# Rework of the kernel's closing stretch: the schedule of the last batch, the engine split once the score passes have ended, and the final half-chunk's tail

A Trainium2 kernel in Tile, reviewed for correctness before it was run.

## The reference

~~~python
import numpy as np
import jax
import jax.numpy as jnp
def _softmax(x, axis=-1):
    return jax.nn.softmax(x, axis=axis)
def _gelu(x):
    return jax.nn.gelu(x, approximate=True)
def _silu(x):
    return jax.nn.silu(x)
def _sigmoid(x):
    return jax.nn.sigmoid(x)
def _layernorm(x, axis=-1, eps=1e-05):
    m = jnp.mean(x, axis=axis, keepdims=True)
    v = jnp.var(x, axis=axis, keepdims=True)
    return (x - m) / jnp.sqrt(v + eps)
def _scatter_add(tgt, idx, src, axis=0):
    return tgt.at[idx].add(src)
def _segment_sum(src, seg, n):
    return jax.ops.segment_sum(src, seg, n)
kernel_name = 'mk_adaln_d1_jaxref_r4_ba4b26'
def setup_inputs(seed: int=0):
    np.random.seed(seed)
    _w = jnp.asarray
    def _L0_attn_setup():
        import jax, jax.numpy as jnp
        import numpy as np
        NUM_HEADS = 16
        key = jax.random.key(seed)
        k1, k2, k3, k4 = jax.random.split(key, 4)
        B, N, D = (4, 512, 256)
        inputs = jax.random.normal(k1, (B, N, D), dtype=jnp.float32)
        w_in = jax.random.normal(k2, (3 * D, D), dtype=jnp.float32) * D ** (-0.5)
        w_out = jax.random.normal(k3, (D, D), dtype=jnp.float32) * D ** (-0.5)
        b_out = jax.random.normal(k4, (D,), dtype=jnp.float32) * 0.02
        return {'inputs': inputs, 'w_in': w_in, 'w_out': w_out, 'b_out': b_out}
    _L0_attn_in = _L0_attn_setup()
    def _L0_ffn_setup():
        import jax, jax.numpy as jnp
        import numpy as np
        DIM = 256
        def _reference_tuple_inner(x, W_r, W_k, W_v, mu_r, mu_k):
            B, T, C = x.shape
            x_prev = jnp.concatenate([jnp.zeros((B, 1, C), x.dtype), x[:, :-1, :]], axis=1)
            xr = mu_r * x + (1.0 - mu_r) * x_prev
            xk = mu_k * x + (1.0 - mu_k) * x_prev
            r = jax.nn.sigmoid(jnp.einsum('btc,dc->btd', xr, W_r))
            k = jnp.einsum('btc,dc->btd', xk, W_k)
            k_act = jnp.square(jax.nn.relu(k))
            out = r * jnp.einsum('btc,dc->btd', k_act, W_v)
            new_state = x[:, -1, :]
            return (out, new_state)
        key = jax.random.key(seed)
        ks = jax.random.split(key, 6)
        B, T, C = (8, 512, DIM)
        x = jax.random.normal(ks[0], (B, T, C), dtype=jnp.float32)
        s = 1.0 / np.sqrt(C)
        W_r = jax.random.uniform(ks[1], (C, C), jnp.float32, -s, s)
        W_k = jax.random.uniform(ks[2], (C, C), jnp.float32, -s, s)
        W_v = jax.random.uniform(ks[3], (C, C), jnp.float32, -s, s)
        mu_r = jax.random.uniform(ks[4], (C,), jnp.float32)
        mu_k = jax.random.uniform(ks[5], (C,), jnp.float32)
        return {'x': x, 'W_r': W_r, 'W_k': W_k, 'W_v': W_v, 'mu_r': mu_r, 'mu_k': mu_k}
    _L0_ffn_in = _L0_ffn_setup()
    _L0_c = _w((lambda *s: np.random.randn(*s).astype(np.float32) * 0.05)(8, 256))
    _L0_wmod = _w((lambda *s: np.random.randn(*s).astype(np.float32) * 0.05)(256, 6 * 256) * 256 ** (-0.5))
    _d = {'L0_attn_inputs': _L0_attn_in['inputs'], 'L0_attn_w_in': _L0_attn_in['w_in'], 'L0_attn_w_out': _L0_attn_in['w_out'], 'L0_attn_b_out': _L0_attn_in['b_out'], 'L0_ffn_W_r': _L0_ffn_in['W_r'], 'L0_ffn_W_k': _L0_ffn_in['W_k'], 'L0_ffn_W_v': _L0_ffn_in['W_v'], 'L0_ffn_mu_r': _L0_ffn_in['mu_r'], 'L0_ffn_mu_k': _L0_ffn_in['mu_k'], 'L0_c': _L0_c, 'L0_wmod': _L0_wmod}
    _x0 = _d['L0_attn_inputs']
    _d['L0_attn_inputs'] = jax.random.normal(jax.random.fold_in(jax.random.key(seed), 1), (8, 1024, 256), dtype=_x0.dtype)
    del _x0
    return _d
def reference(L0_attn_inputs, L0_attn_w_in, L0_attn_w_out, L0_attn_b_out, L0_ffn_W_r, L0_ffn_W_k, L0_ffn_W_v, L0_ffn_mu_r, L0_ffn_mu_k, L0_c, L0_wmod):
    def _L0_attn_ref(inputs, w_in, w_out, b_out):
        import jax, jax.numpy as jnp
        import numpy as np
        NUM_HEADS = 16
        B, N, D = inputs.shape
        H = NUM_HEADS
        Hd = D // H
        qkv = jnp.einsum('bnd,ed->bne', inputs, w_in)
        q, k, v = jnp.split(qkv, 3, axis=-1)
        q = q.reshape(B, N, H, Hd).transpose(0, 2, 1, 3)
        k = k.reshape(B, N, H, Hd).transpose(0, 2, 1, 3)
        v = v.reshape(B, N, H, Hd).transpose(0, 2, 1, 3)
        scores = jnp.einsum('bhqd,bhkd->bhqk', q, k) * Hd ** (-0.5)
        causal = jnp.triu(jnp.ones((N, N), dtype=bool), k=1)
        scores = jnp.where(causal, -jnp.inf, scores)
        attn = jax.nn.softmax(scores, axis=-1)
        out = jnp.einsum('bhqk,bhkd->bhqd', attn, v)
        out = out.transpose(0, 2, 1, 3).reshape(B, N, D)
        return jnp.einsum('bnd,ed->bne', out, w_out) + b_out
    def _L0_ffn_ref(x, W_r, W_k, W_v, mu_r, mu_k):
        import jax, jax.numpy as jnp
        import numpy as np
        DIM = 256
        def _reference_tuple_inner(x, W_r, W_k, W_v, mu_r, mu_k):
            B, T, C = x.shape
            x_prev = jnp.concatenate([jnp.zeros((B, 1, C), x.dtype), x[:, :-1, :]], axis=1)
            xr = mu_r * x + (1.0 - mu_r) * x_prev
            xk = mu_k * x + (1.0 - mu_k) * x_prev
            r = jax.nn.sigmoid(jnp.einsum('btc,dc->btd', xr, W_r))
            k = jnp.einsum('btc,dc->btd', xk, W_k)
            k_act = jnp.square(jax.nn.relu(k))
            out = r * jnp.einsum('btc,dc->btd', k_act, W_v)
            new_state = x[:, -1, :]
            return (out, new_state)
        return _reference_tuple_inner(x, W_r, W_k, W_v, mu_r, mu_k)[0]
    x = L0_attn_inputs
    mod = (_silu(L0_c) @ L0_wmod).reshape(L0_c.shape[0], 6, 1, -1)
    sa, ca, ga, sb, cb, gb = (mod[:, 0], mod[:, 1], mod[:, 2], mod[:, 3], mod[:, 4], mod[:, 5])
    ga = (2 * (ga >= 0) - 1) * jnp.maximum(jnp.abs(ga), 0.25)
    gb = (2 * (gb >= 0) - 1) * jnp.maximum(jnp.abs(gb), 0.25)
    h = _layernorm(x, axis=-1) * (1 + ca) + sa
    x = x + ga * _L0_attn_ref(h, L0_attn_w_in, L0_attn_w_out, L0_attn_b_out)
    h = _layernorm(x, axis=-1) * (1 + cb) + sb
    x = x + gb * _L0_ffn_ref(h, L0_ffn_W_r, L0_ffn_W_k, L0_ffn_W_v, L0_ffn_mu_r, L0_ffn_mu_k)
    return x
_drawn_inputs = setup_inputs
def setup_inputs(seed=0):
    import zlib
    import numpy as np
    out = dict(_drawn_inputs(seed))
    spreads = {}
    factors = {'L0_attn_b_out': 25.454,
     'L0_ffn_W_r': 8.0,
     'L0_ffn_W_k': 3.02,
     'L0_ffn_W_v': 2.769,
     'L0_ffn_mu_r': 8.0,
     'L0_ffn_mu_k': 5.006}
    for name, (base, spread) in spreads.items():
        noise = np.random.default_rng([zlib.crc32(name.encode()), seed]).standard_normal(out[name].shape)
        drawn = base * np.exp(spread * noise) if base else spread * noise
        out[name] = jnp.asarray(drawn.astype(out[name].dtype))
    for name, factor in factors.items():
        out[name] = (out[name] * factor).astype(out[name].dtype)
    return out
~~~

## The kernel before

This version passed the check below.

Parts that the change does not touch are left out, as marked.

~~~python
from contextlib import ExitStack
import concourse.bass as bass
import concourse.tile as tile
from concourse import mybir
from concourse.masks import make_identity
from concourse._compat import with_exitstack
F32 = mybir.dt.float32
AF = mybir.ActivationFunctionType
ALU = mybir.AluOpType
AX = mybir.AxisListType
PSUM = bass.MemoryType.PSUM
P = 128
B, N, D = 8, 1024, 256
H, HD = 16, 16
DC = D // P
CW = 512
NC = N // CW
NT = CW // P
HG = 4
NG = H // HG
ST = 32
SP = 8
EPS = 1e-5
SCALE = HD**-0.5
MASKED = -1e30
VW = H * (HD + 1) + ST - HD - 1
KEPT = 4
STEPS = {
# ... lines 29 to 39 left out
WHOLE = tuple(range(NT))
ORDER = ("a", "b", "c", "d", "e", *WHOLE)
ORDER_S = ("a", 0, "b", "e", "c", "d", 1, 2, 3)
FIRST, LAST = ("a", "f", "g"), ("e", "h", "i")
LAG = 9
PIECES = {0: NT, 1: 2 * NT}
GROUPS = {
# ... lines 47 to 51 left out
GROUPS_APART = {
# ... lines 53 to 74 left out
):
    nc = tc.nc
    const = ctx.enter_context(tc.tile_pool(name="const", bufs=1))
    sb = ctx.enter_context(tc.tile_pool(name="sb", bufs=1))
    dram = ctx.enter_context(tc.tile_pool(name="dram", bufs=1, space=bass.MemoryType.DRAM))
    ps_t = ctx.enter_context(tc.tile_pool(name="ps_t", bufs=4, space=PSUM))
    ps_s = ctx.enter_context(tc.tile_pool(name="ps_s", bufs=2, space=PSUM))
    def bank(name):
        return ps_t.tile([P, CW], F32, tag="t", name=name)
    late = [False]
    def bank_apart(name):
        if late[0]:
            return ps_s.tile([P, 2, CW], F32, tag="s", name=name)[:, 0, :]
# ... lines 88 to 91 left out
    class InOrder:
        def __init__(self, engine, always=False):
            self.engine, self.always = engine, always
        def __getattr__(self, name):
            f = getattr(self.engine, name)
            def g(*args, **kwargs):
                made = f(*args, **kwargs)
                if self.always or strict[0] or start[0]:
                    before = issued.get(id(self))
                    if before:
                        tc.add_manual_dep(
# ... lines 103 to 115 left out
    due = []
    def later(f, steps=1, urgent=False):
        if strict[0]:
            due.append((clock[0] + steps, not urgent, f))
# ... lines 120 to 126 left out
    A = {(b, c): {} for b in range(B) for c in range(NC)}
    G = [dict() for _ in range(B)]
    U = [dict() for _ in range(B * NG)]
    def tokens(ap, b, c):
        return ap[b, c * CW : (c + 1) * CW, :].rearrange("(t p) d -> p t d", p=P)
    def load_xa(b, c):
        place = dict(tag="xb", bufs=3) if (b, c) == (0, 1) else dict(tag="xa")
        A[b, c]["xa"] = sb.tile([P, NT, D], F32, name=f"xa{b}_{c}", **place)
        sync.dma_start(A[b, c]["xa"], tokens(x, b, c))
    load_xa(0, 0)
    def load(ap, cols, name):
        t = const.tile([P, DC, cols], F32, tag=name, name=name)
# ... lines 139 to 142 left out
    for n, k in enumerate((0, 1, 3, 4)):
        wm.append(sb.tile([P, DC, D], F32, tag="w", bufs=8, name=f"wm{n}"))
# ... lines 145 to 149 left out
    for c in range(DC):
        padded.append(
            sb.tile([P, 2 * H, ST], F32, tag="mix", bufs=2, name=f"padded{c}")
# ... lines 153 to 166 left out
    wqk_sb = const.tile([P, DC, 2 * D], F32, tag="wqk_sb", name="wqk_sb")
    wv_sb = load(wv, D, "wv_sb")
    wgate = const.tile([P, DC, 2, D], F32, tag="wgate", name="wgate")
# ... lines 170 to 178 left out
    mus = const.tile([P, 2, DC], F32, tag="mus", name="mus")
    for n, mu in enumerate((mu_r, mu_k)):
        sync.dma_start(mus[:, n, :], mu.rearrange("(c p) -> p c", p=P))
    b_bc = const.tile([P, D], F32, tag="b_bc", name="b_bc")
    sync.dma_start(b_bc, b_out.partition_broadcast(P))
    ident = const.tile([P, P], F32, tag="ident", name="ident")
    make_identity(nc, ident)
    m_half = const.tile([P, NT], F32, tag="m_half", name="m_half")
    pool.memset(m_half, -0.5)
    q_of, k_of = [], []
    for u in range(KEPT):
        q_of.append(const.tile([P, N], F32, tag=f"q{u}", name=f"q{u}"))
        k_of.append(const.tile([P, N], F32, tag=f"k{u}", name=f"k{u}"))
    zero = const.tile([P, 1], F32, tag="zero", name="zero")
    one = const.tile([P, 1], F32, tag="one", name="one")
# ... lines 194 to 199 left out
    for n in range(2 * NC):
        v_of.append(const.tile([P, NT, VW], F32, tag=f"v{n}", name=f"v{n}"))
    padded_of = [
        [
            [
                dram.tile([NC, 2 * HG, ST, CW], F32, tag=f"pad{m}{n}{half}", name=f"pad{m}{n}{half}")
# ... lines 206 to 224 left out
    modT = const.tile([P, 4, DC, B], F32, tag="modT", name="modT")
    sg = const.tile([P, DC, B], F32, tag="sg", name="sg")
    def modulation(n0):
        pm = bank(f"pm{n0}")
        for n in (n0, n0 + 1):
            for f in range(DC):
                at = ((n - n0) * DC + f) * B
                for c in range(DC):
                    pe.matmul(
                        pm[:, at : at + B],
                        wm[n][:, c, f * P : (f + 1) * P],
                        scT[:, c, :],
# ... lines 237 to 243 left out
    SHIFT_A, SCALE_A, SHIFT_B, SCALE_B = range(4)
    gates_of = dram.tile([B, 2 * D], F32, tag="gates", name="gates")
    def gates():
        pg = bank("pg")
        for c in range(DC):
            pe.matmul(
                pg[:B, :],
                scT[:, c, :],
# ... lines 252 to 255 left out
        both = sb.tile([B, 2, 2 * D], F32, tag="h", bufs=2, name="gates")
        sign, gate = both[:, 0, :], both[:, 1, :]
        act.activation(gate, pg[:B, :], AF.Abs)
        act.copy(sign, pg[:B, :])
        pool.tensor_scalar(sign, sign, 0.0, 2.0, ALU.is_ge, ALU.mult)
        pool.tensor_scalar_max(gate, gate, 0.25)
        pool.tensor_scalar_add(sign, sign, -1.0)
        pool.tensor_mul(gate, gate, sign)
        pool.tensor_scalar_mul(gate[:, D:], gate[:, D:], 0.5)
        later(lambda: sync.dma_start(gates_of, gate))
    def rows_of_gates(b):
        G[b]["gates"] = sb.tile([P, 2 * D], F32, tag="gates", name=f"gates{b}")
        sync.dma_start(G[b]["gates"], gates_of[b, :].partition_broadcast(P))
    def fold(b, n):
        gate = G[b]["gates"]
        name, of = (("wo", wo_sb), ("wv", wfv_sb))[n]
        G[b][name] = sb.tile([P, DC, D], F32, tag=f"{name}b", bufs=2, name=f"{name}b{b}")
        for c in range(DC):
            pool.tensor_mul(G[b][name][:, c, :], of[:, c, :], gate[:, n * D : (n + 1) * D])
        if n == 0:
            G[b]["bias"] = sb.tile([P, D], F32, tag="biasb", bufs=2, name=f"biasb{b}")
            pool.tensor_mul(G[b]["bias"], b_bc, gate[:, :D])
    def statistics(xt, S, tag, half):
        if half == 0:
            S["st"] = sb.tile([P, NT, 6], F32, tag="st", bufs=2, name=f"st{tag}")
            S["mv"] = sb.tile([P, NT, 2], F32, tag="mv", bufs=2, name=f"mv{tag}")
            S["rs"] = sb.tile([P, NT], F32, tag="rs", bufs=2, name=f"rs{tag}")
            S["away"] = sb.tile([P, NT], F32, tag="away", bufs=2, name=f"away{tag}")
        st, mv, rs = S["st"], S["mv"], S["rs"]
        for t in (2 * half, 2 * half + 1):
            dve.bn_stats(st[:, t, :], xt[:, t, :])
            dve.bn_aggr(mv[:, t, :], st[:, t, :])
        of = slice(2 * half, 2 * half + 2)
        dve.tensor_scalar_add(rs[:, of], mv[:, of, 1], EPS)
        pool.tensor_tensor(rs[:, of], rs[:, of], m_half[:, of], ALU.pow)
        away = S["away"][:, of]
        pool.tensor_mul(away, mv[:, of, 0], rs[:, of])
        pool.tensor_scalar_mul(away, away, -1.0)
    def normalise(xt, S, tag, half):
        if half == 0:
            S["h"] = sb.tile([P, NT, D], F32, tag="h", bufs=2, name=f"h{tag}")
        h, mv, rs = S["h"], S["mv"], S["rs"]
        for t in (2 * half, 2 * half + 1):
            if strict[0]:
                act.activation(
                    h[:, t, :],
                    xt[:, t, :],
                    AF.Identity,
                    bias=S["away"][:, t : t + 1],
                    scale=rs[:, t : t + 1],
                )
            else:
                dve.tensor_scalar(
                    h[:, t, :],
# ... lines 310 to 312 left out
                    ALU.subtract,
                    ALU.mult,
                )
    def transposed(h, to, b, d, shift, scale, name):
        pt = bank(name)
        for t in range(NT):
            pe.transpose(
                pt[:, t * P : (t + 1) * P], h[:, t, d * P : (d + 1) * P], ident
            )
        by, at = modT[:, scale, d, b : b + 1], modT[:, shift, d, b : b + 1]
        if d and shift == SHIFT_A:
            dve.tensor_scalar(to, pt, by, at, ALU.mult, ALU.add)
        else:
            act.activation(to, pt, AF.Identity, bias=at, scale=by)
    def rows(to, lhs, rhs, ts):
        for n, t in enumerate(ts):
            for d in range(DC):
                pe.matmul(
                    to[:, n * D : (n + 1) * D],
                    lhs[:, d, t * P : (t + 1) * P],
# ... lines 333 to 336 left out
    def prep(b, c):
        S = A[b, c]
        def stats(half):
            statistics(S["xa"], S, f"a{b}_{c}", half)
        def norm(half):
            normalise(S["xa"], S, f"a{b}_{c}", half)
            if half == 0:
                return
            nxt = b * NC + c + 1
            if 1 < nxt < B * NC:
                later(lambda: load_xa(nxt // NC, nxt % NC))
        def turn():
            S["hT"] = sb.tile([P, DC, CW], F32, tag="hT", bufs=2, name=f"hT{b}_{c}")
            for d in range(DC):
                name = f"pta{b}_{c}_{d}"
                transposed(S["h"], S["hT"][:, d, :], b, d, SHIFT_A, SCALE_A, name)
        def qk(n, half):
            pq = bank(f"pq{b}_{c}_{n}_{half}")
            at = n * D + half * P
            for d in range(DC):
                pe.matmul(
                    pq,
                    wqk_sb[:, d, at : at + P],
                    S["hT"][:, d, :],
                    start=(d == 0),
                    stop=(d == DC - 1),
                )
            w = sb.tile([P, CW], F32, tag="qk", bufs=2, name=f"qk{b}_{c}_{n}_{half}")
            if n == 0:
                act.mul(w, pq, SCALE)
            else:
                act.copy(w, pq)
            later(lambda: sync.dma_start(padded_of[b % 2][n][half][c, :, :HD, :], w))
        def v(t0):
            pv = bank(f"pv{b}_{c}_{t0}")
            rows(pv, S["hT"], wv_sb, (t0, t0 + 1))
            to = v_of[(b * NC + c) % (2 * NC)]
            act.copy(
                to[:, t0 : t0 + 2, : H * (HD + 1)].rearrange(
                    "p t (h e) -> p t h e", e=HD + 1
                )[:, :, :, :HD],
                pv.rearrange("p (t h e) -> p t h e", t=2, e=HD),
            )
        return dict(
            stats0=lambda: stats(0),
            stats1=lambda: stats(1),
            norm0=lambda: norm(0),
            norm1=lambda: norm(1),
            turn=turn,
            q0=lambda: qk(0, 0),
            k0=lambda: qk(1, 0),
# ... lines 388 to 392 left out
    def direct(c, n, g):
        pq = bank(f"pd{c}_{n}_{g}")
        for d in range(DC):
            pe.matmul(
                pq,
                padded[d][:, n * H + g * HG : n * H + (g + 1) * HG, :].rearrange("p h e -> p (h e)"),
# ... lines 399 to 415 left out
    def maxima(u, k, half):
        V = U[u]
        q, kk = q_of[u % KEPT], k_of[u % KEPT]
        js = (2 * half, 2 * half + 1)
        pp = ps_s.tile([P, 2, CW], F32, tag="s", name=f"pp{u}_{k}_{half}")
        parts, at = [], 0
        for c, i, diagonal in STEPS[k]:
            if ("max", c) not in V:
                V["max", c] = sb.tile(
# ... lines 425 to 465 left out
    def join(u, c):
        V = U[u]
# ... lines 468 to 470 left out
    def subtract(u, c):
        V = U[u]
# ... lines 473 to 478 left out
        row = sb.tile([HG, CW], F32, tag="mrow", name=f"mrow{u}_{c}")
# ... lines 480 to 491 left out
    def weights(u, k, half):
        diagonal = STEPS[k][0][2]
        V = U[u]
        q, kk = q_of[u % KEPT], k_of[u % KEPT]
        js = (2 * half, 2 * half + 1)
        pw = [ps_t.tile([P, CW], F32, tag="t", name=f"pw{u}_{k}_{j}") for j in js]
# ... lines 498 to 511 left out
        def exponentials():
            w = sb.tile([P, 2, CW], F32, tag="w", bufs=8, name=f"w{u}_{k}_{half}")
# ... lines 514 to 532 left out
    def attend(u, k):
        c, steps, _ = groups_of(u)[k]
        V = U[u]
# ... lines 536 to 551 left out
        if ("o", c) not in V:
            V["o", c] = sb.tile([P, CW], F32, tag="o", bufs=3, name=f"o{u}_{c}")
            act.copy(V["o", c], po)
        elif strict[0]:
            more = sb.tile([P, CW], F32, tag="more", bufs=2, name=f"more{u}_{k}")
# ... lines 557 to 560 left out
    def gather(u, c):
        V = U[u]
        b, g = divmod(u, NG)
        S = A[b, c]
        if g == 0:
            S["oT"] = sb.tile([P, DC, CW], F32, tag=f"oT{c}", bufs=2, name=f"oT{b}_{c}")
        if g % 2 == 0:
            S["od"] = dram.tile([2 * HG, ST, CW], F32, tag="od", bufs=4, name=f"od{u}_{c}")
# ... lines 569 to 574 left out
    def turn_sums(u, c):
# ... lines 576 to 579 left out
        inv = sb.tile([P, NT, HG], F32, tag="few", bufs=2, name=f"inv{u}_{c}")
        dve.reciprocal(inv, pt.rearrange("p (t j s) -> p t j s", t=NT, s=ST)[:, :, :, HD])
        wide = sb.tile([P, NT, HG, ST], F32, tag="over", bufs=2, name=f"wide{u}_{c}")
        dve.tensor_copy(wide, inv.unsqueeze(3).to_broadcast([P, NT, HG, ST]))
        U[u]["wide", c] = wide
    def gather_last(u, c):
# ... lines 586 to 604 left out
        if c:
            side_by_side()
        else:
            later(side_by_side)
    def spread_sums(b, c, d):
        S = A[b, c]
        S["few", d] = sb.tile([2 * HG * SP, CW // SP], F32, tag="few", bufs=2, name=f"few{b}_{c}_{d}")
        sync.dma_start(S["few", d], S["od"][:, HD, :].rearrange("h (s q) -> h s q", s=SP))
    def invert(b, c, d):
        few = A[b, c]["few", d]
        dve.reciprocal(few, few)
    def write_over(b, c, d):
        S = A[b, c]
        over = dram.tile([2 * HG, CW], F32, tag="over", bufs=4, name=f"over{b}_{c}_{d}")
        sync.dma_start(over.rearrange("h (s q) -> (h s) q", s=SP), S["few", d])
        S["overs", d] = over
    def read_over(b, c, d):
        S = A[b, c]
        S["over", d] = sb.tile([P, CW], F32, tag="over", bufs=2, name=f"ov{b}_{c}_{d}")
        sync.dma_start(
            S["over", d],
            S["overs", d].unsqueeze(1).to_broadcast([2 * HG, HD, CW]),
        )
    def divide(b, c, d):
        S = A[b, c]
        pool.tensor_mul(S["oT"][:, d, :], S["oT"][:, d, :], S["over", d])
    def post(b, c):
        S = A[b, c]
        before = {}
        def load_xb():
            S["x"] = sb.tile([P, NT, D], F32, tag="xb", bufs=3, name=f"xb{b}_{c}")
            sync.dma_start(S["x"], tokens(x, b, c))
        def bias():
            for t in range(NT):
                pool.tensor_add(S["x"][:, t, :], S["x"][:, t, :], G[b]["bias"])
        def flat(t0):
            return S["x"][:, t0 : t0 + 2, :].rearrange("p t e -> p (t e)")
        def project(t0):
            py = bank_apart(f"py{b}_{c}_{t0}")
            rows(py, S["oT"], G[b]["wo"], (t0, t0 + 1))
            dve.tensor_add(flat(t0), flat(t0), py)
        def stats(half):
            statistics(S["x"], S, f"b{b}_{c}", half)
        def norm(half):
            normalise(S["x"], S, f"b{b}_{c}", half)
        def turn():
            S["h2T"] = sb.tile([P, DC, CW + 1], F32, tag="h2T", name=f"h2T{b}_{c}")
            if c == 0:
                pool.memset(S["h2T"][:, :, 0:1], 0.0)
            else:
                pool.tensor_copy(S["h2T"][:, :, 0:1], A[b, 0]["edge"])
            for d in range(DC):
                to = S["h2T"][:, d, 1:]
                transposed(S["h"], to, b, d, SHIFT_B, SCALE_B, f"ptb{b}_{c}_{d}")
        def mix():
            if c == 0:
                S["edge"] = sb.tile([P, DC, 1], F32, tag="edge", name=f"edge{b}")
                pool.tensor_copy(S["edge"], S["h2T"][:, :, CW:])
            S["step"] = sb.tile([P, DC, CW], F32, tag="step", name=f"step{b}_{c}")
            S["mix"] = sb.tile([P, DC, CW], F32, tag="mix", bufs=2, name=f"mix{b}_{c}")
            for d in range(DC):
                pool.tensor_sub(
                    S["step"][:, d, :], S["h2T"][:, d, 1:], S["h2T"][:, d, :CW]
                )
        def mixed(n, d):
            dve.scalar_tensor_tensor(
                (S["mix"], S["step"])[n][:, d, :],
                S["step"][:, d, :],
                mus[:, n, d : d + 1],
                S["h2T"][:, d, :CW],
                ALU.mult,
                ALU.add,
            )
        def receptance(t0):
            pr = bank_apart(f"pr{b}_{c}_{t0}")
            rows(pr, S["mix"], wr_sb, (t0, t0 + 1))
            r = sb.tile([P, CW], F32, tag="r", bufs=2, name=f"r{b}_{c}_{t0}")
            act.activation(r, pr, AF.Tanh, scale=0.5)
            S["r", t0] = r
        def key(e):
            pk = bank_apart(f"pk{b}_{c}_{e}")
            for d in range(DC):
                pe.matmul(
                    pk,
                    wk_sb[:, d, e * P : (e + 1) * P],
                    S["step"][:, d, :],
                    start=(d == 0),
                    stop=(d == DC - 1),
                )
            if e == 0:
                S["ka"] = sb.tile([P, DC, CW], F32, tag="mix", bufs=2, name=f"ka{b}_{c}")
            ka = S["ka"][:, e, :]
            act.activation(ka, pk, AF.Relu)
            pool.tensor_mul(ka, ka, ka)
        def multiplied(t0):
            S["pv", t0] = pv = bank_apart(f"pkv{b}_{c}_{t0}")
            rows(pv, S["ka"], G[b]["wv"], (t0, t0 + 1))
        def valued(t0):
            r, pv = S["r", t0], S["pv", t0]
            dve.scalar_tensor_tensor(r, r, 1.0, pv, ALU.add, ALU.mult)
            pool.tensor_add(flat(t0), flat(t0), r)
            if t0:
                later(lambda: sync.dma_start(tokens(out, b, c), S["x"]))
        def tail(other):
            def both(f):
                f(0)
                f(1)
            def columns(half):
                return slice(half * CW // 2, (half + 1) * CW // 2)
            both(lambda half: project(2 * half))
            other["multiplied0"]()
            st = sb.tile([P, NT, 6], F32, tag="st", bufs=2, name="st_last")
            mv = sb.tile([P, NT, 2], F32, tag="mv", bufs=2, name="mv_last")
            rs = sb.tile([P, NT], F32, tag="rs", bufs=2, name="rs_last")
            h = sb.tile([P, NT, D], F32, tag="h", bufs=2, name="h_last")
            def normal(half):
                ts = (2 * half, 2 * half + 1)
                for t in ts:
                    dve.bn_stats(st[:, t, :], S["x"][:, t, :])
                    dve.bn_aggr(mv[:, t, :], st[:, t, :])
                of = slice(2 * half, 2 * half + 2)
                dve.tensor_scalar_add(rs[:, of], mv[:, of, 1], EPS)
                pool.tensor_tensor(rs[:, of], rs[:, of], m_half[:, of], ALU.pow)
                if half:
                    pool.tensor_mul(away, mv[:, of, 0], rs[:, of])
                    pool.tensor_scalar_mul(away, away, -1.0)
                for n, t in enumerate(ts):
                    if half:
                        act.activation(
                            h[:, t, :],
                            S["x"][:, t, :],
                            AF.Identity,
                            bias=away[:, n : n + 1],
                            scale=rs[:, t : t + 1],
                        )
                        continue
                    dve.tensor_scalar(
                        h[:, t, :],
                        S["x"][:, t, :],
                        mv[:, t, 0:1],
                        rs[:, t : t + 1],
                        ALU.subtract,
                        ALU.mult,
                    )
            away = sb.tile([P, 2], F32, tag="away", bufs=2, name="away_last")
            both(normal)
            h2T = sb.tile([P, DC, CW + 1], F32, tag="h2T", name="h2T_last")
            pool.tensor_copy(h2T[:, :, 0:1], A[b, 0]["edge"])
            def turned(half):
                pt = bank(f"pt_last{half}")
                for d in range(DC):
                    for n in range(2):
                        pe.transpose(
                            pt[:, (d * 2 + n) * P : (d * 2 + n + 1) * P],
                            h[:, 2 * half + n, d * P : (d + 1) * P],
                            ident,
                        )
                for d in range(DC):
                    act.activation(
                        h2T[:, d, 1 + half * CW // 2 : 1 + (half + 1) * CW // 2],
                        pt[:, d * CW // 2 : (d + 1) * CW // 2],
                        AF.Identity,
                        bias=modT[:, SHIFT_B, d, b : b + 1],
                        scale=modT[:, SCALE_B, d, b : b + 1],
                    )
            turned(0)
            other["multiplied2"]()
            turned(1)
            step = sb.tile([P, DC, CW], F32, tag="step", name="step_last")
            S["mix"] = sb.tile([P, DC, CW], F32, tag="mix", bufs=2, name="mix_last")
            def mixed_half(half):
                of = columns(half)
                for d in range(DC):
                    dve.tensor_sub(
                        step[:, d, of],
                        h2T[:, d, 1 + half * CW // 2 : 1 + (half + 1) * CW // 2],
                        h2T[:, d, of],
                    )
                for n in range(2):
                    for d in range(DC):
                        dve.scalar_tensor_tensor(
                            (S["mix"], step)[n][:, d, of],
                            step[:, d, of],
                            mus[:, n, d : d + 1],
                            h2T[:, d, of],
                            ALU.mult,
                            ALU.add,
                        )
            both(mixed_half)
            other["valued0"](), other["valued2"]()
            S["ka"] = sb.tile([P, DC, CW], F32, tag="mix", bufs=2, name="ka_last")
            def keys(half):
                of = columns(half)
                pk = bank(f"pk_last{half}").rearrange("p (e n) -> p e n", e=DC)
                for e in range(DC):
                    for d in range(DC):
                        pe.matmul(
                            pk[:, e, :],
                            wk_sb[:, d, e * P : (e + 1) * P],
                            step[:, d, of],
                            start=(d == 0),
                            stop=(d == DC - 1),
                        )
                ka = S["ka"][:, :, of]
                act.activation(ka, pk, AF.Relu)
                dve.tensor_mul(ka, ka, ka)
            both(lambda half: (receptance(2 * half), keys(half)))
            def values(half):
                t0 = 2 * half
                pv = bank(f"pkv_last{half}")
                rows(pv, S["ka"], G[b]["wv"], (t0, t0 + 1))
                r = S["r", t0]
                dve.scalar_tensor_tensor(r, r, 1.0, pv, ALU.add, ALU.mult)
                dve.tensor_add(flat(t0), flat(t0), r)
                (sync, act)[half].dma_start(
                    tokens(out, b, c)[:, t0 : t0 + 2, :], S["x"][:, t0 : t0 + 2, :]
                )
            both(values)
        return dict(
            load=load_xb,
            bias=bias,
            project0=lambda: project(0),
            project2=lambda: project(2),
            stats0=lambda: stats(0),
            stats1=lambda: stats(1),
            norm0=lambda: norm(0),
            norm1=lambda: norm(1),
            turn=turn,
            mix=mix,
            mixed00=lambda: mixed(0, 0),
            mixed01=lambda: mixed(0, 1),
            mixed10=lambda: mixed(1, 0),
            mixed11=lambda: mixed(1, 1),
            receptance0=lambda: receptance(0),
            receptance2=lambda: receptance(2),
            key0=lambda: key(0),
            key1=lambda: key(1),
            multiplied0=lambda: multiplied(0),
            multiplied2=lambda: multiplied(2),
            valued0=lambda: valued(0),
            valued2=lambda: valued(2),
            value0=lambda: (multiplied(0), valued(0)),
            value2=lambda: (multiplied(2), valued(2)),
            tail=tail,
        )
    soon = []
    def step(T, T1, S, now, fill):
        alone = not (T and S)
        if not S and not late[0]:
            late[0] = True
        clock[0] = now
        transfers()
        parts = []
        for half in range(2):
            if T:
                parts.append((half, weights(*T, half)))
            if S:
                parts.append((half, maxima(*S, half if alone else 1 - half)))
        for half in range(1 if alone else 2):
            some = [p for at, p in parts if alone or at == half]
            for m in range(2):
                for products, _ in some:
                    products(m)
            for _, after in some:
                after()
        while soon and soon[0][0] <= now:
            soon.pop(0)[1]()
        for f in fill:
            f()
        if not S and not fill:
            pt = bank_apart(f"heat{now}")
            for n in range(5):
                pe.transpose(pt[:, :P], ident, ident)
        if T1 and T1[1] in groups_of(T1[0]):
            finish(T1, now)
        if S:
            u = S[0]
            for c, _, _ in STEPS[S[1]]:
                left[u, c] = left.get((u, c), PIECES[c]) - 1
                if left[u, c] == 0:
                    join(u, c)
                    soon.append((now + 1, lambda c=c: subtract(u, c)))
        soon.sort(key=lambda z: z[0])
    def finish(T, now):
        u, k = T
        attend(u, k)
        c, _, ends = groups_of(u)[k]
        if ends:
            b, g = divmod(u, NG)
            if u >= B * NG - 2:
                soon.append((now + 1, lambda: turn_sums(u, c)))
                soon.append((now + 2, lambda: gather_last(u, c)))
                return
            soon.append((now + 1, lambda: gather(u, c)))
            if g % 2:
                for n, f in enumerate((spread_sums, invert, write_over, read_over)):
                    soon.append((now + 2 + n, lambda f=f: f(b, c, g // 2)))
                soon.append((now + 7, lambda: divide(b, c, g // 2)))
    left = {}
    n_fill = NG * len(ORDER)
    y, z = B * NG - 2, B * NG - 1
    units = [(u, k) for u in range(y) for k in ORDER]
    units_s = [(u, k) for u in range(y) for k in (ORDER_S if u else ORDER)]
    order_s = [
        *units_s,
# ... lines 910 to 922 left out
    POST = """
    -12 x.load; -6 x.bias; 6 x.project0; 7 x.stats0; 7 y.load; 8 x.project2; 9 x.stats1; 9 x.norm0;
    10 x.norm1; 10 y.bias; 11 x.turn; 12 x.mix; 13 x.mixed00; 13 x.mixed01; 15 x.mixed10;
    15 y.project0; 16 y.stats0; 17 y.norm0; 17 y.project2; 17 x.mixed11; 18 y.stats1;
    19 x.receptance0; 19 y.norm1; 20 y.turn; 20 x.receptance2; 20 x.key0; 21 y.mix; 22 x.key1;
    22 y.mixed00; 22 y.mixed01; 24 x.value0; 24 y.mixed10; 25 y.mixed11; 26 x.value2;
    28 y.receptance0; 29 y.receptance2; 29 y.key0; 31 y.key1; 33 y.value0; 35 y.value2
    """
    POST_LAST = """
    -12 x.load; -6 x.bias; 4 x.project0; 6 x.project2; 7 x.stats0; 7 y.load; 8 x.stats1; 8 y.bias;
    9 x.norm0; 9 y.project0; 10 x.norm1; 10 x.turn; 11 x.mix; 11 y.project2; 12 x.mixed00;
    12 y.stats0; 13 x.mixed01; 13 x.mixed10; 13 x.receptance0; 14 x.mixed11; 15 x.receptance2;
    15 y.stats1; 16 y.norm0; 17 x.key0; 17 y.norm1; 18 x.key1; 18 y.turn; 19 y.mix; 20 x.value0;
    20 y.mixed00; 21 y.mixed01; 21 y.mixed10; 22 x.value2; 22 y.mixed11; 22 y.receptance0;
    23 y.receptance2; 24 y.key0; 25 y.key1; 26 y.value0; 27 y.value2
    """
    PREP = """
    -9 m.stats0; -8 m.stats1; -6 m.norm0; -4 m.norm1; -3 m.turn; -2 n.stats0; 0 n.stats1; 1 m.q0;
    2 n.norm0; 2 m.k0; 2 m.v0; 4 n.norm1; 4 m.v2; 4 m.q1; 6 n.turn; 10 m.k1; 11 n.q0; 11 n.k0;
    13 n.q1; 13 n.k1; 22 n.v0; 31 n.v2
    """
    GATES = "16 rows; 26 fold0; 34 fold1"
    START = """
    0 n.turn; 4 m.q1; 5 m.k1; 6 n.q1; 7 n.k1; 8 m.v0; 10 m.v2; 11 n.v0; 13 n.v2
    """
    PREP_FIRST = """
    6 m.stats0; 7 m.stats1; 8 m.norm0; 9 m.norm1; 10 m.turn; 11 m.q0; 11 n.stats0; 11 m.k0;
    12 n.stats1; 13 n.norm0; 14 n.norm1; 15 n.turn; 15 n.q0; 17 n.k0; 19 m.v0; 20 m.v2; 20 m.q1;
    22 m.k1; 22 n.q1; 24 n.k1; 26 n.v0; 28 n.v2
    """
    END = """
    16 x.load; 18 x.bias; 26 y.load; 28 x.project0; 28 y.bias; 29 x.project2; 30 x.stats0;
    30 x.stats1; 31 x.norm0; 32 x.norm1; 32 x.turn; 33 x.mix; 34 x.mixed00; 34 x.mixed01;
    34 x.mixed10; 34 x.mixed11; 35 x.receptance0; 36 x.receptance2
    """
    def place(table, at, **of):
        for item in table.split(";"):
            n, name = item.split()
            whose, _, what = name.rpartition(".")
            f = of[whose][what] if whose else of[what]
            (early if what.startswith("norm") else slots)[at + int(n)].append(f)
    first, second = prep(0, 0), prep(0, 1)
    place(START, 0, m=first, n=second)
    for n, of in (
        (0, (0, 0, 1)),
        (1, (1, 0, 0)),
# ... lines 969 to 972 left out
    ):
        slots[n].append(lambda of=of: direct(*of))
    slots[3].append(lambda: compact())
    for n, m, half in ((1, 0, 1), (4, 1, 0), (6, 1, 1), (8, 0, 0)):
# ... lines 977 to 981 left out
    for u in range(2, B * NG):
        n = max((u - 3) * len(ORDER) + LAG + 1, LAG + u)
        if u >= NG and u % NG == 0:
            n += len(ORDER)
        slots[n].append(lambda u=u: to_chip(u))
    ready = {}
    for b in range(B):
        at = LAG + b * n_fill
        ready[b] = post(b, 0), post(b, 1)
        if b:
            place(POST if b < B - 1 else POST_LAST, at, x=ready[b - 1][0], y=ready[b - 1][1])
        if b < B - 1:
            place(PREP if b else PREP_FIRST, at, m=prep(b + 1, 0), n=prep(b + 1, 1))
        place(
            GATES,
            at if b < B - 1 else at - LAG,
            rows=lambda b=b: rows_of_gates(b),
            fold0=lambda b=b: fold(b, 0),
            fold1=lambda b=b: fold(b, 1),
        )
    place(END, at, x=ready[b][0], y=ready[b][1])
    mask = const.tile([P, CW], F32, tag="mask", name="mask")
    pool.memset(mask, 0.0)
    pool.affine_select(
        out=mask,
        in_=mask,
        pattern=[[-1, CW]],
# ... lines 1009 to 1013 left out
    below = const.tile([P, 1], F32, tag="below", name="below")
    def warm(count, name):
        pt = bank(name)
        for n in range(count):
            pe.matmul(pt[:, :P], ident, ident, start=True, stop=True)
    def compact():
        for c in range(DC):
            act.copy(
                wqk_sb[:, c, :].rearrange("p (h e) -> p h e", e=HD), padded[c][:, :, :HD]
            )
    start[0] = True
    dve.tensor_reduce(
        below, ident.rearrange("p (j m s) -> p j m s", m=2, s=HD)[:, :, 1, :], AX.XY, ALU.add
    )
    clear_strips(3)
    warm(18, "warm0")
    act.activation(sg, scT, AF.Tanh, scale=0.5)
    dve.tensor_scalar(sg, sg, 1.0, 0.5, ALU.add, ALU.mult)
    dve.tensor_mul(scT, scT, sg)
    for n in range(2):
        clear_v(n)
    first["stats0"](), first["stats1"]()
    first["norm0"](), first["norm1"]()
    modulation(0)
    first["turn"]()
    direct(0, 0, 0), direct(0, 1, 0)
    for f in ("stats0", "stats1", "norm0", "norm1"):
        second[f]()
    start[0] = False
    strict[0] = True
    for now, f in enumerate(e + f for e, f in zip(early, slots)):
        step(
            order_t[now - LAG] if now >= LAG else None,
            order_t[now - LAG - 1] if now > LAG else None,
            order_s[now] if now < len(order_s) else None,
            now,
            f,
        )
    strict[0] = False
    finish(order_t[-1], len(slots))
    for n, f in ((1, "key0"), (2, "key1")):
        soon.append((len(slots) + n, ready[B - 1][0][f]))
    soon.sort(key=lambda z: z[0])
    strict[0] = True
    while soon or due:
        clock[0] += 1
        transfers()
        while soon and soon[0][0] <= clock[0]:
            soon.pop(0)[1]()
    strict[0] = False
    ready[B - 1][1]["tail"](ready[B - 1][0])
def kernel(
    L0_attn_inputs,
# ... lines 1067 to 1076 left out
):
# ... lines 1078 to 1083 left out
    given = {
        "x": L0_attn_inputs,
        "wqk": qk.reshape(2 * H * ST, D).T,
        "wv": w_in[2 * D :].T,
        "wo": np.asarray(L0_attn_w_out).T,
        "b_out": L0_attn_b_out,
# ... lines 1090 to 1096 left out
    }
    nc = bacc.Bacc("TRN2", target_bir_lowering=False, num_devices=1)
    arrays, args = {}, []
    for name, a in given.items():
        a = np.ascontiguousarray(a)
        arrays[f"in_{name}"] = a
        args.append(
            nc.dram_tensor(
# ... lines 1105 to 1107 left out
    args.append(nc.dram_tensor("out_0", (B, N, D), F32, kind="ExternalOutput").ap())
# ... lines 1109 to 1113 left out
~~~

## The change

The change shortens the end of the kernel, where no attention work is left to hide the feed-forward block. Once `late[0]` is set, part of the normalising and modulating moves from ScalarE to VectorE. Late items of batch 6 move to later steps, and the last `receptance2` of chunk (7, 0) moves after the main loop. The tail is written out as one explicit interleaving with every engine held to code order through `start[0]`, and its last output leaves in smaller pieces on two queues.

~~~diff
--- before.py
+++ after.py
@@ -295,9 +295,9 @@
         if half == 0:
             S["h"] = sb.tile([P, NT, D], F32, tag="h", bufs=2, name=f"h{tag}")
         h, mv, rs = S["h"], S["mv"], S["rs"]
         for t in (2 * half, 2 * half + 1):
-            if strict[0]:
+            if strict[0] and not late[0]:
                 act.activation(
                     h[:, t, :],
                     xt[:, t, :],
                     AF.Identity,
@@ -319,9 +319,9 @@
             pe.transpose(
                 pt[:, t * P : (t + 1) * P], h[:, t, d * P : (d + 1) * P], ident
             )
         by, at = modT[:, scale, d, b : b + 1], modT[:, shift, d, b : b + 1]
-        if d and shift == SHIFT_A:
+        if d and (shift == SHIFT_A or late[0]):
             dve.tensor_scalar(to, pt, by, at, ALU.mult, ALU.add)
         else:
             act.activation(to, pt, AF.Identity, bias=at, scale=by)
     def rows(to, lhs, rhs, ts):
@@ -677,9 +677,13 @@
             )
         def receptance(t0):
             pr = bank_apart(f"pr{b}_{c}_{t0}")
             rows(pr, S["mix"], wr_sb, (t0, t0 + 1))
-            r = sb.tile([P, CW], F32, tag="r", bufs=2, name=f"r{b}_{c}_{t0}")
+            name = f"r{b}_{c}_{t0}"
+            if (b, c) == (B - 1, NC - 1):
+                r = sb.tile([P, 2, CW], F32, tag="w", bufs=8, name=name)[:, 0, :]
+            else:
+                r = sb.tile([P, CW], F32, tag="r", bufs=2, name=name)
             act.activation(r, pr, AF.Tanh, scale=0.5)
             S["r", t0] = r
         def key(e):
             pk = bank_apart(f"pk{b}_{c}_{e}")
@@ -705,32 +709,32 @@
             pool.tensor_add(flat(t0), flat(t0), r)
             if t0:
                 later(lambda: sync.dma_start(tokens(out, b, c), S["x"]))
         def tail(other):
-            def both(f):
-                f(0)
-                f(1)
             def columns(half):
                 return slice(half * CW // 2, (half + 1) * CW // 2)
-            both(lambda half: project(2 * half))
-            other["multiplied0"]()
             st = sb.tile([P, NT, 6], F32, tag="st", bufs=2, name="st_last")
             mv = sb.tile([P, NT, 2], F32, tag="mv", bufs=2, name="mv_last")
             rs = sb.tile([P, NT], F32, tag="rs", bufs=2, name="rs_last")
+            away = sb.tile([P, 2], F32, tag="away", bufs=2, name="away_last")
             h = sb.tile([P, NT, D], F32, tag="h", bufs=2, name="h_last")
+            h2T = sb.tile([P, DC, CW + 1], F32, tag="h2T", name="h2T_last")
+            step = sb.tile([P, DC, CW], F32, tag="step", name="step_last")
+            S["mix"] = sb.tile([P, DC, CW], F32, tag="mix", bufs=2, name="mix_last")
             def normal(half):
                 ts = (2 * half, 2 * half + 1)
                 for t in ts:
                     dve.bn_stats(st[:, t, :], S["x"][:, t, :])
                     dve.bn_aggr(mv[:, t, :], st[:, t, :])
                 of = slice(2 * half, 2 * half + 2)
                 dve.tensor_scalar_add(rs[:, of], mv[:, of, 1], EPS)
                 pool.tensor_tensor(rs[:, of], rs[:, of], m_half[:, of], ALU.pow)
-                if half:
+                if half == 0:
                     pool.tensor_mul(away, mv[:, of, 0], rs[:, of])
                     pool.tensor_scalar_mul(away, away, -1.0)
+                    pool.tensor_copy(h2T[:, :, 0:1], A[b, 0]["edge"])
                 for n, t in enumerate(ts):
-                    if half:
+                    if half == 0:
                         act.activation(
                             h[:, t, :],
                             S["x"][:, t, :],
                             AF.Identity,
@@ -745,12 +749,8 @@
                         rs[:, t : t + 1],
                         ALU.subtract,
                         ALU.mult,
                     )
-            away = sb.tile([P, 2], F32, tag="away", bufs=2, name="away_last")
-            both(normal)
-            h2T = sb.tile([P, DC, CW + 1], F32, tag="h2T", name="h2T_last")
-            pool.tensor_copy(h2T[:, :, 0:1], A[b, 0]["edge"])
             def turned(half):
                 pt = bank(f"pt_last{half}")
                 for d in range(DC):
                     for n in range(2):
@@ -766,34 +766,27 @@
                         AF.Identity,
                         bias=modT[:, SHIFT_B, d, b : b + 1],
                         scale=modT[:, SCALE_B, d, b : b + 1],
                     )
-            turned(0)
-            other["multiplied2"]()
-            turned(1)
-            step = sb.tile([P, DC, CW], F32, tag="step", name="step_last")
-            S["mix"] = sb.tile([P, DC, CW], F32, tag="mix", bufs=2, name="mix_last")
             def mixed_half(half):
                 of = columns(half)
+                def one(n, d):
+                    dve.scalar_tensor_tensor(
+                        (S["mix"], step)[n][:, d, of],
+                        step[:, d, of],
+                        mus[:, n, d : d + 1],
+                        h2T[:, d, of],
+                        ALU.mult,
+                        ALU.add,
+                    )
                 for d in range(DC):
                     dve.tensor_sub(
                         step[:, d, of],
                         h2T[:, d, 1 + half * CW // 2 : 1 + (half + 1) * CW // 2],
                         h2T[:, d, of],
                     )
-                for n in range(2):
-                    for d in range(DC):
-                        dve.scalar_tensor_tensor(
-                            (S["mix"], step)[n][:, d, of],
-                            step[:, d, of],
-                            mus[:, n, d : d + 1],
-                            h2T[:, d, of],
-                            ALU.mult,
-                            ALU.add,
-                        )
-            both(mixed_half)
-            other["valued0"](), other["valued2"]()
-            S["ka"] = sb.tile([P, DC, CW], F32, tag="mix", bufs=2, name="ka_last")
+                    one(0, d)
+                one(1, 0), one(1, 1)
             def keys(half):
                 of = columns(half)
                 pk = bank(f"pk_last{half}").rearrange("p (e n) -> p e n", e=DC)
                 for e in range(DC):
@@ -807,20 +800,42 @@
                         )
                 ka = S["ka"][:, :, of]
                 act.activation(ka, pk, AF.Relu)
                 dve.tensor_mul(ka, ka, ka)
-            both(lambda half: (receptance(2 * half), keys(half)))
             def values(half):
                 t0 = 2 * half
                 pv = bank(f"pkv_last{half}")
-                rows(pv, S["ka"], G[b]["wv"], (t0, t0 + 1))
                 r = S["r", t0]
-                dve.scalar_tensor_tensor(r, r, 1.0, pv, ALU.add, ALU.mult)
-                dve.tensor_add(flat(t0), flat(t0), r)
-                (sync, act)[half].dma_start(
-                    tokens(out, b, c)[:, t0 : t0 + 2, :], S["x"][:, t0 : t0 + 2, :]
-                )
-            both(values)
+                for ts in ((t0,), (t0 + 1,)) if half else ((t0, t0 + 1),):
+                    of = slice((ts[0] - t0) * D, (ts[-1] + 1 - t0) * D)
+                    rows(pv[:, of], S["ka"], G[b]["wv"], ts)
+                    xs = flat(t0)[:, of]
+                    dve.scalar_tensor_tensor(r[:, of], r[:, of], 1.0, pv[:, of], ALU.add, ALU.mult)
+                    dve.tensor_add(xs, xs, r[:, of])
+                    (act if ts[0] == NT - 1 else sync).dma_start(
+                        tokens(out, b, c)[:, ts[0] : ts[-1] + 1, :],
+                        S["x"][:, ts[0] : ts[-1] + 1, :],
+                    )
+            start[0] = True
+            project(0)
+            normal(0)
+            project(2)
+            normal(1)
+            other["multiplied0"]()
+            turned(0)
+            other["multiplied2"]()
+            turned(1)
+            late[0] = False
+            mixed_half(0)
+            mixed_half(1)
+            S["ka"] = sb.tile([P, DC, CW], F32, tag="mix", bufs=2, name="ka_last")
+            receptance(0)
+            keys(0)
+            other["valued0"](), other["valued2"]()
+            receptance(2)
+            keys(1)
+            values(0)
+            values(1)
         return dict(
             load=load_xb,
             bias=bias,
             project0=lambda: project(0),
@@ -847,8 +862,12 @@
             value2=lambda: (multiplied(2), valued(2)),
             tail=tail,
         )
     soon = []
+    def heat():
+        pt = bank_apart(f"heat{clock[0]}")
+        for n in range(5):
+            pe.transpose(pt[:, :P], ident, ident)
     def step(T, T1, S, now, fill):
         alone = not (T and S)
         if not S and not late[0]:
             late[0] = True
@@ -871,11 +890,9 @@
             soon.pop(0)[1]()
         for f in fill:
             f()
         if not S and not fill:
-            pt = bank_apart(f"heat{now}")
-            for n in range(5):
-                pe.transpose(pt[:, :P], ident, ident)
+            heat()
         if T1 and T1[1] in groups_of(T1[0]):
             finish(T1, now)
         if S:
             u = S[0]
@@ -930,12 +947,12 @@
     """
     POST_LAST = """
     -12 x.load; -6 x.bias; 4 x.project0; 6 x.project2; 7 x.stats0; 7 y.load; 8 x.stats1; 8 y.bias;
     9 x.norm0; 9 y.project0; 10 x.norm1; 10 x.turn; 11 x.mix; 11 y.project2; 12 x.mixed00;
-    12 y.stats0; 13 x.mixed01; 13 x.mixed10; 13 x.receptance0; 14 x.mixed11; 15 x.receptance2;
+    12 y.stats0; 13 x.mixed01; 13 x.mixed10; 14 x.mixed11; 14 x.receptance0; 15 x.receptance2;
     15 y.stats1; 16 y.norm0; 17 x.key0; 17 y.norm1; 18 x.key1; 18 y.turn; 19 y.mix; 20 x.value0;
     20 y.mixed00; 21 y.mixed01; 21 y.mixed10; 22 x.value2; 22 y.mixed11; 22 y.receptance0;
-    23 y.receptance2; 24 y.key0; 25 y.key1; 26 y.value0; 27 y.value2
+    23 y.receptance2; 26 y.key0; 30 y.key1; 31 y.value0; 33 y.value2
     """
     PREP = """
     -9 m.stats0; -8 m.stats1; -6 m.norm0; -4 m.norm1; -3 m.turn; -2 n.stats0; 0 n.stats1; 1 m.q0;
     2 n.norm0; 2 m.k0; 2 m.v0; 4 n.norm1; 4 m.v2; 4 m.q1; 6 n.turn; 10 m.k1; 11 n.q0; 11 n.k0;
@@ -950,11 +967,11 @@
     12 n.stats1; 13 n.norm0; 14 n.norm1; 15 n.turn; 15 n.q0; 17 n.k0; 19 m.v0; 20 m.v2; 20 m.q1;
     22 m.k1; 22 n.q1; 24 n.k1; 26 n.v0; 28 n.v2
     """
     END = """
-    16 x.load; 18 x.bias; 26 y.load; 28 x.project0; 28 y.bias; 29 x.project2; 30 x.stats0;
-    30 x.stats1; 31 x.norm0; 32 x.norm1; 32 x.turn; 33 x.mix; 34 x.mixed00; 34 x.mixed01;
-    34 x.mixed10; 34 x.mixed11; 35 x.receptance0; 36 x.receptance2
+    16 x.load; 18 x.bias; 26 y.load; 28 x.project0; 28 y.bias; 29 x.stats0; 29 x.project2;
+    30 x.stats1; 30 x.norm0; 31 x.norm1; 31 x.turn; 32 x.mix; 32 x.mixed00; 33 x.mixed01;
+    33 x.mixed10; 33 x.mixed11; 34 heat; 35 x.receptance0
     """
     def place(table, at, **of):
         for item in table.split(";"):
             n, name = item.split()
@@ -998,9 +1015,9 @@
             rows=lambda b=b: rows_of_gates(b),
             fold0=lambda b=b: fold(b, 0),
             fold1=lambda b=b: fold(b, 1),
         )
-    place(END, at, x=ready[b][0], y=ready[b][1])
+    place(END, at, x=ready[b][0], y=ready[b][1], heat=heat)
     mask = const.tile([P, CW], F32, tag="mask", name="mask")
     pool.memset(mask, 0.0)
     pool.affine_select(
         out=mask,
@@ -1050,9 +1067,9 @@
             f,
         )
     strict[0] = False
     finish(order_t[-1], len(slots))
-    for n, f in ((1, "key0"), (2, "key1")):
+    for n, f in ((1, "receptance2"), (2, "key0"), (2, "key1")):
         soon.append((len(slots) + n, ready[B - 1][0][f]))
     soon.sort(key=lambda z: z[0])
     strict[0] = True
     while soon or due:
~~~

## The check

The check is the build for the chip, then a run in the instruction-level simulator with its race detector on. The run must end, and the outputs must be finite and agree with the reference within bounds. The ways it can end:

A. it passes
B. a data race: two accesses to the same memory (SBUF, PSUM or DRAM) that nothing orders, a PSUM bank conflict among them
C. a semaphore race: a wait that different increments can meet, or an increment or clear that is not ordered with a wait and can change what the wait sees
D. deadlock or hang: instructions wait on each other for ever, whether the build finds the cycle, the simulator stops, or the run times out
E. NaN or inf turns up in an output or on the way
F. wrong values: finite, but they differ from the reference by more than the check allows
G. a read of memory that was never written or still holds another tile's data, or an access out of bounds
H. the build refuses the kernel: no space, an operand or instruction that the hardware rules do not allow, or a check of the builder such as low-precision accumulation
I. the chip stops the program with an error

## The review, before the run

The highest risk is slot exhaustion. `start[0] = True` now pins each engine to code order in the tail, so a first write that comes, in code order, before the last access of the tile whose slot it takes can deadlock.

**Tail, PSUM tag "s" (2 slots).** `project(0)`, `project(2)`, `multiplied0` and `multiplied2` take four tiles in turn. The first two are drained by `dve.tensor_add` before the third and fourth are written. The last two stay open until `valued0` and `valued2`. `late[0] = False` comes before `receptance(0)`, so `bank_apart` stops asking for "s" while both slots are held. Without that line this would hang.

**Tail, PSUM tag "t" (4 slots).** The order is two `pt_last`, `pr`, `pk`, `pr`, `pk`, then two `pkv_last`. Each is read before the tile four places later is written.

**Tag "r" (2 slots).** Both slots hold (7, 0)'s gates until `valued0` and `valued2`, yet `receptance(0)` of (7, 1) now runs earlier. That chunk takes its `r` from tag "w" (8 slots, same `[P, 2, CW]` shape). The attention tiles there were consumed before the tail. Only `[:, 0, :]` is written and read.

**Tag "mix" (2 slots).** The order is y6.mix, y6.ka, x7.mix, x7.ka, last mix, last ka.
- x7.mix is first written at 32 and takes y6.mix's slot, free since `23 y.receptance2`. y6.ka lives on until 33.
- x7.ka is written after the loop.
- The last mix needs x7's `receptance2`, which runs in the `soon` loop.
- The last ka needs x7's two `multiplied` calls, which precede `keys(0)`.

**Single-slot tags.** `step`: y6's `key1` is at 30 and x7's `mix` at 32; x7's keys precede the tail. `h2T`: the new first write is `pool.tensor_copy(h2T[:, :, 0:1], ...)` in `normal(0)`, after all of x7's `mixed` calls. `edge` was written in x7's `mix`.

**xb (3 slots).** y7.load at 26 needs x6.x. Its `value2` stays at 22 and the store follows a step later.

**Schedule order.** `early` runs before `slots` in a step. Thus norm0 at 30 follows stats0 at 29, and norm1 at 31 follows stats1 at 30. Turn at 31 follows norm1. In slot 33 `mixed10` and `mixed11` come after both `mixed0x`, so the in-place update of `step` is safe. `34 heat` resolves through the branch with no dot, and `heat` is passed to `place`.

**Numerics.** `normal(0)` now uses scale `rs` and bias `-mean*rs`; `of` is columns 0 to 1 and `away[:, n : n + 1]` matches. `normal(1)` uses subtract then multiply. Both are the same layernorm. The VectorE form in `transposed` gives `pt*by + at`, as the activation does, and its two `pt` tiles are in separate banks. `mixed_half(0)` reads `h2T` columns 0 to 256, all written by `turned(0)` and the edge copy.

**Least trusted place: `values(1)`.** One bank now holds two matmul groups with a VectorE read between them. For t=2, columns 0:256 are written and then read. For t=3, columns 256:512 are written with a fresh start flag. The Trainium skill's PSUM page says the start flag clears status bits over the whole bank, not data. The first group is complete by then, and `rows` already opened two groups in one bank this way.

The same page says a PE write against a VectorE access in the same bank and quadrant is a collision. Both halves belong to one tile, and the framework orders accesses to one bank of a tile, so the second group waits for the read. This costs overlap but is not a race. The slices of `r`, `flat(t0)` and `out` agree (256 columns per token block), and the two queues store disjoint token blocks.

**Remaining doubt.** `act.dma_start` now gets an order edge behind earlier ScalarE work. It is the last ScalarE instruction, so no cycle can form. `valued2`'s store goes through `later` with `strict[0]` false, as in the old tail. No `both(` call is left in `tail`.

A 0.88, B 0.02, C 0.01, D 0.04, E 0.01, F 0.02, G 0.01, H 0.01, I 0.00

Forecast: A.

## The result

The version passed the check. It also gave the right result on a Trainium2 chip.

## An earlier try

An earlier version of this change deadlocked:

~~~text
DeadlockException: Deadlock detected!
Tile r7_1_0_14502 (needed by I-14503, InstActivation from kernel.py::98) is waiting for a slot of tag 'r' of pool 'sb' (bufs=2); all of that tag's slots are held by r7_0_0_14304, r7_0_2_14398.
If the tiles on a line above must be live at the same time, raise bufs= for their tag or give some of them another tag.
  line 1122, in kernel: with tile.TileContext(nc) as tc:
~~~

From that version to this one:

~~~diff
--- before.py
+++ after.py
@@ -672,19 +672,23 @@
                 S["step"][:, d, :],
                 mus[:, n, d : d + 1],
                 S["h2T"][:, d, :CW],
                 ALU.mult,
                 ALU.add,
             )
         def receptance(t0):
             pr = bank_apart(f"pr{b}_{c}_{t0}")
             rows(pr, S["mix"], wr_sb, (t0, t0 + 1))
-            r = sb.tile([P, CW], F32, tag="r", bufs=2, name=f"r{b}_{c}_{t0}")
+            name = f"r{b}_{c}_{t0}"
+            if (b, c) == (B - 1, NC - 1):
+                r = sb.tile([P, 2, CW], F32, tag="w", bufs=8, name=name)[:, 0, :]
+            else:
+                r = sb.tile([P, CW], F32, tag="r", bufs=2, name=name)
             act.activation(r, pr, AF.Tanh, scale=0.5)
             S["r", t0] = r
         def key(e):
             pk = bank_apart(f"pk{b}_{c}_{e}")
             for d in range(DC):
                 pe.matmul(
                     pk,
                     wk_sb[:, d, e * P : (e + 1) * P],
                     S["step"][:, d, :],
~~~

## Why

The earlier try decides the central point. It has the same tail order and differs only in where `receptance` puts its result.

**Tag "r".** The message names the waiter `r7_1_0_14502` and the holders `r7_0_0_14304` and `r7_0_2_14398`. In code order the holders come first:
- r7_0_0 is written by `35 x.receptance0`.
- r7_0_2 is written by the `receptance2` that the closing `soon` loop runs.
- The waiter's Tanh comes next, at `receptance(0)` in the tail.
- The reads that free the holders come last, at `other["valued0"](), other["valued2"]()`.

The Tanh waited for a slot that only those later reads release. The reads could not move ahead, because `start[0] = True` keeps code order. VectorE's `dve.tensor_mul(ka, ka, ka)` of `keys(0)` stands before `valued0`. It needs the Relu of `keys(0)`, which stands behind the waiting Tanh on ScalarE. The message does not print this path. It is read from the tail, and some of the `InOrder` lines are left out.

The old tail ran both `valued` calls before `receptance`, so two slots were enough. The passing version takes the last chunk's gates from `tag="w", bufs=8`. The final attention weights use that tag, and `finish(order_t[-1], len(slots))` reads them before the tail.

**PSUM tag "s" (2 slots).** `multiplied0` and `multiplied2` hold both slots until the `valued` calls. `late[0] = False` sends the later `receptance` products elsewhere, and `turned`, `keys` and `values` use `bank`. Without that line `receptance(0)` would need a third live slot and close the same kind of cycle (not run). Where `bank_apart` goes instead is in lines left out.

**Tags "mix" and "step".** y6's ka is written at 26 and read until 33. x7's mix is first written at 32, in the slot that `23 y.receptance2` freed. x7's ka is written after the loop. The single `step` slot passes from y6 (last read at `30 y.key1`) to x7 (first write at `32 x.mix`). Had `y.key1` been placed after `x.mix`, the new `step` would have waited on a read later in code order, which deadlocks if that read stands on TensorE behind work that needs the new `step` (not run).

**h2T and away.** `normal(0)` copies the edge column before `mixed_half(0)` reads it, and x7's last `mixed` call comes earlier. Both tests on the half became `half == 0`. Changing only the one at the activation would have made ScalarE read `away` before its write (not run).

**mixed_half.** `one(0, d)` precedes `one(1, d)`, which overwrites `step` in place. Swapping the two would build `mix` from overwritten values (not run).

**values(1).** Two matmul groups share one bank, one after the other, since `values(1)` calls `rows` once for each token block and a call finishes its products over `d`. The Trainium skill's page "PSUM — Partial Sum Buffer" says a group's opening flag clears status bits, not data, so the finished first group keeps its sums. The two accesses to one bank of one tile are ordered by the framework.

The evidence does not separate the other changes from one another: only the "r" placement was tried both ways. It also says nothing about whether the tail became faster.

## On a chip

A simulator pass leaves open whether real engine timing exposes an ordering fault. The Trainium skill's "PSUM — Partial Sum Buffer" page says colliding bank accesses raise an error and mostly give wrong data on silicon. Here the result was also right on a Trainium2 chip, but how many chip runs that covers is not shown.

## The review in hindsight

The forecast was right, and the step that decided it was the "r" paragraph: "Both slots hold (7, 0)'s gates until `valued0` and `valued2`, yet `receptance(0)` of (7, 1) now runs earlier." That is the situation the earlier try's message reports, and the review saw that the move to tag "w" resolves it.

Two steps were thinner than they look. The review did not follow the cycle through `dve.tensor_mul(ka, ka, ka)` and the Relu, so it showed that a slot is missing but not why `valued0` could not run first. It also wrote "The attention tiles there were consumed before the tail" without the line that shows it, `finish(order_t[-1], len(slots))`.

The place it named as least trusted, `values(1)`, held. The place where an earlier version really failed was the "r" tag.

## What to carry to other kernels

When a tail is interleaved again and its engines are pinned to code order, list for each tag the first writes and last accesses in the new order, and count live tiles against `bufs`. Moving a consumer behind the next producer adds a live tile even when no tile is added to the code. Then check whether the releasing read can run early, or stands on its engine behind work that depends on the waiter. If it does, give the new tile another tag whose tiles are already dead, and check that tag's count too.
